# A change to a kernel

A Trainium2 kernel in raw Bass. Each change is traced through the code before it is run; then its result is given, and at the end why.

## The inputs

The reference program's inputs, by name, type and shape:

~~~text
x: float32 [6250, 256]
src: int32 [100000]
dst: int32 [100000]
L0_gnn_W_layer: float32 [256, 256]
L0_gnn_b_layer: float32 [256]
L0_gnn_w_a1: float32 [1, 256]
L0_gnn_b_a1: float32 [1]
L0_gnn_w_a2: float32 [1, 256]
L0_gnn_b_a2: float32 [1]
L0_mix_wq: float32 [256, 256]
L0_mix_bq: float32 [256]
L0_mix_wk: float32 [256, 256]
L0_mix_bk: float32 [256]
L0_mix_wv: float32 [256, 256]
L0_mix_bv: float32 [256]
L0_mix_wo: float32 [256, 256]
L0_mix_bo: float32 [256]
L0_ffn_W_fx: float32 [256, 512]
L0_ffn_b_fx: float32 [512]
L0_ffn_W_x: float32 [256, 512]
L0_ffn_b_x: float32 [512]
L0_ffn_W_slice: float32 [64, 64]
L0_ffn_b_slice: float32 [64]
L0_ffn_W_q: float32 [64, 64]
L0_ffn_W_k: float32 [64, 64]
L0_ffn_W_v: float32 [64, 64]
L0_ffn_W_out: float32 [512, 256]
L0_ffn_b_out: float32 [256]
L0_ffn_temperature: float32 [1, 8, 1, 1]
~~~

## The kernel

This version passes the check below. Parts that the changes do not touch are left out, as marked.

~~~python
from contextlib import ExitStack
import concourse.bass as bass
from concourse import mybir
F32 = mybir.dt.float32
I32 = mybir.dt.int32
BF16 = mybir.dt.bfloat16
F16 = mybir.dt.float16
ALU = mybir.AluOpType
ACT = mybir.ActivationFunctionType
AX = mybir.AxisListType.X
N = 6250
D = 256
E = 100000
R = 125
RP = 126
T = N // R
DC = D // 128
JW = 784
JF = E // 128
BW = 56
NB = JW // BW
SB = 7
NS = JW // SB
SPB = BW // SB
HW = BW // 2
GPB = SPB // 2
GS = 8
# ... lines 28 to 30 left out
CH = Q * 128
CHG = CH // GS
ITEMS = T + (E + NB * T * (GS - 1) // 1) // CH
U = 3
TAIL = T % U or U
ITEMS += (TAIL - ITEMS) % U
MIN_ROUNDS, MAX_ROUNDS = (T - TAIL) // U, (ITEMS - TAIL) // U
# ... lines 38 to 40 left out
HEADS = 8
HD = D // HEADS
FH = 8
G = 64
INNER = FH * G
# ... lines 46 to 48 left out
NORM_EPS = 1e-6
SLICE_SCALE = G ** -0.5
class Arena:
    def __init__(self, tensor, start, end):
        self.tensor, self.at, self.end = tensor, start, end
    def take(self, partitions, *shape, dtype=F32):
        n = 1
        for s in shape:
            n *= s
        words = n if dtype in (F32, I32) else (n + 1) // 2
        assert self.at + words <= self.end, (self.at, words, self.end)
        ap = self.tensor[0:partitions, self.at:self.at + words]
        self.at += words
        if dtype != F32:
            ap = ap.bitcast(dtype)
        if len(shape) == 2:
            ap = ap.rearrange("p (a b) -> p a b", a=shape[0])
        if len(shape) == 3:
            ap = ap.rearrange("p (a b c) -> p a b c", a=shape[0], b=shape[1])
        return ap
def bass_gps(nc, x, src, dst, gnn_W, gnn_b, gnn_wa1, gnn_ba1, gnn_wa2, gnn_ba2,
# ... lines 70 to 72 left out
    with ctx:
        def sem(name):
            return ctx.enter_context(nc.semaphore(name))
        def row(v):
            return v.rearrange("(a d) -> a d", a=1)
        psum = ctx.enter_context(nc.psum_tensor("psum", [128, 8 * 512], F32))
        bank = [psum[:, 512 * i:512 * (i + 1)] for i in range(8)]
        X = ctx.enter_context(nc.sbuf_tensor("X", [R, T, D], F32))
        BIG_W = T * INNER
        REST_W = 14400
        big = ctx.enter_context(nc.sbuf_tensor("big", [128, BIG_W], F32))
# ... lines 84 to 89 stand in the diff
        ones = keep.take(128, 128)
        iota_r = keep.take(128, 128)
        A12 = keep.take(R, T, 2)
        item_tile = keep.take(1, ITEMS + 1, dtype=I32)
        was_last = keep.take(128, ITEMS + 2)
        is_last = was_last[:, 1:ITEMS + 2]
        job_of = keep.take(1, T, dtype=I32)
        slice_norm = keep.take(128, IC)
        is_same = keep.take(R, ITEMS + 1)
# ... lines 99 to 104 stand in the diff
            marker = a.take(128, 2 * NS - 1, dtype=F16)
# ... lines 106 to 127 left out
            shared_at = a.at
# ... lines 129 to 134 left out
            low, high = p.take(128, JW, dtype=I32), p.take(128, JW, dtype=I32)
# ... lines 136 to 143 left out
            total, chunks, base_of = p.take(128, T), p.take(128, T), p.take(128, T)
# ... lines 145 to 151 stand in the diff
            empty = b.take(128, Q, 2, dtype=I32)
            low2, high2 = b.take(128, JW, 2, dtype=F16), b.take(128, JW, 2, dtype=F16)
            later = b.at
            b = Arena(big, 0, T * INNER)
            cmp = b.take(128, ITEMS, T)
            edges_in, x_in, slots_empty = sem("edges_in"), sem("x_in"), sem("slots_empty")
            pool_made, empty_made, pads = sem("pool_made"), sem("empty_made"), sem("pads")
            rk, flags = sem("rank_step"), sem("flags")
            hot_done, counted, summed = sem("hot_done"), sem("counted"), sem("block_sums")
            masks, coded, csum_made, first_made = sem("masks"), sem("coded"), sem("csum_made"), sem("first_made")
            table_part, offsets_made, table_ready, starts_psum = sem("table_part"), sem("offsets_made"), sem("table_ready"), sem("starts_psum")
            ranked, chosen, selected = sem("ranked"), sem("chosen"), sem("selected")
            ints, hot_pos, moved_made, placed_psum = (sem(n) for n in ("ints", "hot_pos", "moved_made", "placed_psum"))
            unpacked, segs, slots_ready, edges_ready = sem("unpacked"), sem("segs"), sem("slots_ready"), sem("edges_ready")
            stats = a.take(R, T, 6)
            mean, var, rstd, shift = a.take(R, T), a.take(R, T), a.take(R, T), a.take(R, T)
            xn, ht = a.take(R, 2, D + 1), a.take(R, 2, TW)
# ... lines 169 to 175 stand in the diff
            W = b.take(128, DC, D)
            WT = b.take(128, DC, D)
            gb_all = b.take(R, D)
            wa = b.take(128, DC, 2)
            va = b.take(128, DC, 2)
# ... lines 181 to 197 stand in the diff
            va_psum, va_done, stats_done, std_done = sem("va_psum"), sem("va_done"), sem("stats_done"), sem("std_done")
            xn_done, xnT_psum, xnT_done = sem("xn_done"), sem("xnT_psum"), sem("xnT_done")
            av_psum, av_done, table_out = sem("av_psum"), sem("av_done"), [sem("table_out0"), sem("table_out1")]
            k_psum, kb_done, km_done, ke_done, ks_done = (sem(n) for n in ("k_psum", "kb_done", "km_done", "ke_done", "ks_done"))
# ... lines 202 to 209 stand in the diff
                    for to, of in ((srci, src), (dsti, dst)):
                        sp.dma_start(to[:, 0:JF], of[0:128 * JF].rearrange("(p j) -> p j", p=128)).then_inc(edges_in, 16)
                    sp.wait_ge(pads, 2)
                    with nc.allow_non_contiguous_dma(reason="the last edges, one a partition"):
                        for to, of in ((srci, src), (dsti, dst)):
                            sp.dma_start(to[0:E - 128 * JF, JF:JF + 1],
                                         of[128 * JF:E].rearrange("(p a) -> p a", a=1)).then_inc(edges_in, 16)
                    sp.wait_ge(empty_made, 1)
# ... lines 218 to 221 left out
                    for lo, hi in ((0, 112), (112, R)):
                        sp.dma_start(X[lo:hi], xv[lo:hi]).then_inc(x_in, 16)
# ... lines 224 to 227 left out
                    loads = [(wq, chunked(mix_wq)), (wk, chunked(mix_wk)), (wv, chunked(mix_wv)), (wo, chunked(mix_wo)),
                             (W, chunked(gnn_W)), (wa[:, :, 0], column(gnn_wa1.rearrange("a d -> (a d)"))),
# ... lines 230 to 236 stand in the diff
                    assert len(loads) == 15
                    with sp.Fori(0, T // 2) as k:
                        for u in range(2):
# ... lines 240 to 247 stand in the diff
                    pool.memset(dsti[:, JF:JW], 0).then_inc(pads, 1)
                    pool.iota(iota_i, [[1, 128]], base=0, channel_multiplier=0).then_inc(pool_made, 1)
                    pool.iota(iota2_i, [[1, ITEMS]], base=0, channel_multiplier=0).then_inc(pool_made, 1)
                    pool.iota(group_id_i, [[128, GC]], base=0, channel_multiplier=1).then_inc(pool_made, 1)
                    pool.memset(empty, 0).then_inc(empty_made, 1)
                    pool.memset(marker, 0.0).then_inc(pool_made, 1)
                    pool.memset(ident, 0.0).then_inc(pool_made, 1)
                    pool.memset(ones, 1.0).then_inc(pool_made, 1)
# ... lines 256 to 258 left out
                    pool.affine_select(out=ident, in_=ident, compare_op=ALU.not_equal, fill=1.0, base=0,
                                       pattern=[[-1, 128]], channel_multiplier=1).then_inc(pool_made, 1)
                    pool.affine_select(out=before, in_=before, compare_op=ALU.is_gt, fill=0.0, base=0,
                                       pattern=[[1, 128]], channel_multiplier=-1).then_inc(pool_made, 1)
# ... lines 263 to 268 left out
                    pool.affine_select(out=by_block, in_=by_block, compare_op=ALU.is_ge, fill=0.0, base=0,
                                       pattern=[[-SPB, NB], [0, SPB]], channel_multiplier=1).then_inc(masks, 1)
                    pool.wait_ge(masks, 4)
                    pool.affine_select(out=by_block, in_=by_block, compare_op=ALU.is_ge, fill=0.0, base=SPB - 1,
                                       pattern=[[SPB, NB], [0, SPB]], channel_multiplier=-1).then_inc(masks, 1)
                    before_b = blocks_before.rearrange("k (b s) -> k b s", s=SPB)
                    pool.affine_select(out=before_b, in_=before_b, compare_op=ALU.is_gt, fill=0.0, base=0,
                                       pattern=[[SPB, NB], [0, SPB]], channel_multiplier=-1).then_inc(masks, 1)
                    pool.affine_select(out=block_first, in_=block_first, compare_op=ALU.not_equal, fill=1.0, base=0,
                                       pattern=[[-SPB, NB]], channel_multiplier=1).then_inc(masks, 1)
                    pool.wait_ge(masks, 5)
                    pool.affine_select(out=earlier, in_=in_block, compare_op=ALU.is_gt, fill=0.0, base=0,
                                       pattern=[[1, NS]], channel_multiplier=-1).then_inc(masks, 1)
                    pool.wait_ge(slots_empty, 16)
                    for n in range(NB):
# ... lines 284 to 286 left out
                        for c in range(GC):
                            pool.indirect_dma_start(
                                groups, bass.IndirectOffsetOnAxis(ap=slot_buf[:, u, c:c + 1], axis=0),
                                edge_buf[:, u, c * GS:(c + 1) * GS, :].rearrange("p k w -> p (k w)"), None
                            ).then_inc(scattered[u], 16)
# ... lines 292 to 303 stand in the diff
                        return ap.rearrange("p j t -> p (j t)")
# ... lines 305 to 375 left out
                    def turn(t, u):
                        pe.wait_ge(xn_done, t + 1)
                        for c in range(DC):
                            mm = pe.transpose(bank[0][:, c * R:(c + 1) * R], xn[:, u, c * 128:(c + 1) * 128],
                                              ident[0:R, 0:R])
                        mm.then_inc(xnT_psum, 1)
# ... lines 382 to 428 left out
                    pe.wait_ge(head_done, 4)
                    for c in range(DC):
# ... lines 431 to 434 left out
                        mm = pe.matmul(o, bv[:, c * 128:(c + 1) * 128], ksum[:, c * 128:(c + 1) * 128],
                                       start=False, stop=True)
                    mm.then_inc(head_psum, 1)
                    pe.wait_ge(head_done, 8)
# ... lines 439 to 467 stand in the diff
                    pe.matmul(bank[3][:, 0:1], ones[0:1, :], mins[0:1, 1:2], start=True, stop=True).then_inc(head_psum, 1)
                @block.scalar
                def _(act):
                    act.wait_ge(stats_done, 2)
                    act.activation(rstd, var, ACT.Sqrt).then_inc(std_done, 1)
                    def turned(t, u):
                        act.wait_ge(xnT_psum, t + 1)
                        act.copy(xnT[:, u].rearrange("p c r -> p (c r)"), bank[0][:, 0:DC * R]).then_inc(xnT_done, 1)
                    def k_and_q(t, u, ahead):
                        if ahead:
                            act.wait_ge(q_psum, t)
                            turned(t + 1, 1 - u)
                        act.wait_ge(km_done, t + 1)
                        act.activation(km, km, ACT.Exp).then_inc(ke_done, 1)
                        act.wait_ge(q_done, t)
                        act.wait_ge(qm_done, 2 * t + 2)
                        for c in range(DC):
                            act.activation(qr[:, c, :], bank[3][:, c * R:(c + 1) * R], ACT.Relu,
                                           bias=bq[:, c:c + 1]).then_inc(qe_done, 1)
                        act.activation(qm.rearrange("p c r -> p (c r)"), qm.rearrange("p c r -> p (c r)"),
                                       ACT.Exp).then_inc(qe_done, 1)
# ... lines 489 to 495 left out
                def _(dve):
                    n = [0]
                    def step(ins):
                        n[0] += 1
                        ins.then_inc(rk, 1)
                        dve.wait_ge(rk, n[0])
# ... lines 502 to 708 left out
                    dve.tensor_copy(WT.rearrange("p c n -> p (c n)"), bank[1][:, :]).then_inc(va_done, 1)
# ... lines 710 to 716 stand in the diff
                        dve.wait_ge(k_psum, t + 1)
                        dve.tensor_tensor(kb, bank[2][0:R, 0:D], bk, ALU.add).then_inc(kb_done, 1)
                        dve.wait_ge(kb_done, t + 1)
                        dve.tensor_scalar(km, kb, 0.0, None, ALU.min).then_inc(km_done, 1)
                        dve.wait_ge(h_psum, t + 1)
                        dve.tensor_tensor(ht[:, u, 0:D], bank[4 + u][0:R, 0:D], gb_all, ALU.add).then_inc(h_done, 1)
                        dve.wait_ge(q_psum, t + 1)
                        dve.wait_ge(q_done, t)
                        for c in range(DC):
                            dve.tensor_scalar(qm[:, c, :], bank[3][:, c * R:(c + 1) * R], bq[:, c:c + 1], 0.0,
                                              ALU.add, ALU.min).then_inc(qm_done, 1)
# ... lines 728 to 734 stand in the diff
                            t = 2 * k + u
# ... lines 736 to 794 stand in the diff
            b = Arena(big, 0, BIG_W)
# ... lines 796 to 812 left out
            zero_row = a.take(1, 512)
# ... lines 814 to 828 left out
            base, base_left = a.take(R, T), a.take(R, T)
# ... lines 830 to 838 left out
            TURNS = [range(g, min(g + 8, Q)) for g in range(0, Q, 8)]
# ... lines 840 to 852 stand in the diff
            y_done, yT_psum, yT_done, l_psum, l_top, l_sub, l_exp, l_tot, l_inv, sw_done, sum_psum, swT_done, sw_out, ln_step, norm_done = (
                sem(n) for n in ("y_done", "yT_psum", "yT_done", "l_psum", "l_top", "l_sub", "l_exp", "l_tot", "l_inv",
                                 "sw_done", "sum_psum", "swT_done", "sw_out", "ln_step", "norm_done"))
            log_done, rs_done, swT_psum = sem("log_done"), sem("rs_done"), sem("swT_psum")
            with nc.Block() as block:
                @block.sync
                def _(sp):
                    with nc.allow_non_contiguous_dma(reason="columns of small vectors"):
                        sp.dma_start(Wx, W_x.rearrange("(c p) n -> p c n", p=128)).then_inc(fw_in, 16)
                        sp.dma_start(Wsl, W_slice).then_inc(fw_in, 16)
                        sp.dma_start(bx, b_x.rearrange("(h j) -> j h", h=FH)).then_inc(fw_in, 16)
                        sp.dma_start(bsl, row(b_slice).to_broadcast([128, G])).then_inc(fw_in, 16)
                        sp.dma_start(temp, temperature.rearrange("a h b c -> (a b c) h").to_broadcast([128, FH])
                                     ).then_inc(fw_in, 16)
                    more = sp.value_load(rounds, min_val=MIN_ROUNDS, max_val=MAX_ROUNDS)
                    view = groups[0:DUMP].rearrange("g w -> (g w)").rearrange("(c p f) -> c p f", p=128, f=2 * Q)
                    def load(i, u):
# ... lines 870 to 882 stand in the diff
                    def gather(k, u):
# ... lines 884 to 902 left out
                def _(pe):
                    more = pe.value_load(rounds, min_val=MIN_ROUNDS, max_val=MAX_ROUNDS)
# ... lines 905 to 928 left out
                    def turn(i, u):
                        pe.wait_ge(s_rows, i + 1)
                        for g, qs in enumerate(TURNS):
                            pe.wait_ge(s_turned, NG * i + g + 1)
                            for j, q in enumerate(qs):
                                mm = pe.transpose(bank16[g][:, j * 128:(j + 1) * 128], O[:, u, q, 0:R], ident16)
                            mm.then_inc(v_turned, 1)
# ... lines 936 to 956 left out
                    def turn_y(n, u):
                        pe.wait_ge(y_done, n + 1)
                        pe.wait_ge(swT_done, n)
                        for c in range(DC):
                            mm = pe.transpose(bank[bF][:, c * R:(c + 1) * R], y[:, u, c * 128:(c + 1) * 128],
                                              ident[0:R, 0:R])
                        mm.then_inc(yT_psum, 1)
# ... lines 964 to 975 left out
                    def tokens(n, u):
                        for c in range(IC):
# ... lines 978 to 1005 stand in the diff
                    tokens(last, TAIL % U)
                    turn_y(last + 1, (TAIL + 1) % U)
                    logits(last + 1)
                    turn_weights(last + 1)
                    tokens(last + 1, (TAIL + 1) % U)
                    for b in range(2):
                        mm = pe.matmul(bank[bSum + b][:, :], zero_row[:, 0:128], zero_row, start=False, stop=True,
                                       skip_group_check=True)
                    mm.then_inc(sum_psum, 1)
                    pe.wait_ge(sum_psum, last + 3)
                @block.scalar
                def _(act):
                    act.preload_act_table_set("natural_log_exp_and_others")
                    more = act.value_load(rounds, min_val=MIN_ROUNDS, max_val=MAX_ROUNDS)
# ... lines 1020 to 1032 left out
                    def turned_y(n):
                        act.wait_ge(yT_psum, n + 1)
                        act.wait_ge(l_psum, n)
                        act.copy(yT.rearrange("p c r -> p (c r)"), bank[bF][:, 0:DC * R]).then_inc(yT_done, 1)
# ... lines 1037 to 1042 stand in the diff
                        act.wait_ge(norm_done, n)
                        act.copy(swT.rearrange("p c r -> p (c r)"), bank[bF][:, 0:IC * RP]).then_inc(swT_done, 1)
                        act.wait_ge(swT_done, n + 1)
                        act.dma_start(sw_store[bass.ds(n, 1)].rearrange("c p f -> (c p) f"),
# ... lines 1047 to 1052 left out
                    def normalise(i, u):
# ... lines 1054 to 1056 left out
                        act.activation(y[:, u], X[:, tile, :], ACT.Identity, bias=shift2, scale=scale2).then_inc(y_done, 1)
                    def step(i, u, ahead):
                        act.wait_ge(s_small, SM * i + SM)
                        act.activation(fade, mo, ACT.Exp).then_inc(s_fade, 1)
                        turned_y(i)
                        act.wait_ge(s_z, SZ * i + SZ)
                        act.activation(weight, z, ACT.Exp).then_inc(s_exp, 1)
                        if ahead:
                            scores(i + 1, (u + 1) % U, 0)
                        soft_exp(i)
# ... lines 1067 to 1072 stand in the diff
                    turned(0)
# ... lines 1074 to 1077 left out
                    with act.Fori(MIN_ROUNDS - 1, more) as k:
# ... lines 1079 to 1082 left out
                    last = U * more + TAIL
# ... lines 1084 to 1092 left out
                def _(dve):
                    more = dve.value_load(rounds, min_val=MIN_ROUNDS, max_val=MAX_ROUNDS)
# ... lines 1095 to 1099 left out
                    dve.memset(top, 0.0).then_inc(half_used[2], 1)
# ... lines 1101 to 1106 stand in the diff
                    dve.memset(ident_one[:, R:RP], 1.0).then_inc(fw_done, 1)
                    dve.tensor_copy(ident_one[:, 0:R], ident[0:R, 0:R]).then_inc(fw_done, 1)
                    dve.memset(AGG, 0.0).then_inc(s_fin, 1)
                    dve.tensor_copy(ident16, ident).then_inc(s_set, 1)
                    dve.memset(left, 0.0).then_inc(s_turned, NG)
                    dve.tensor_copy(row_id, iota_r[:, 1:RP + 1]).then_inc(s_fin, 1)
                    dve.tensor_scalar(base, A12[:, :, 0], a2min[0:R], None, ALU.add).then_inc(s_base, 1)
                    dve.wait_ge(s_base, 1)
                    dve.tensor_copy(base_parts[:, :, 0], base).then_inc(s_base, 1)
# ... lines 1116 to 1157 left out
                    def add_sums(i, done, count):
                        dve.wait_ge(done, count)
                        dve.scalar_tensor_tensor(AGG, AGG, keepf, bank[bAgg][0:R, 0:D + 1], ALU.mult,
                                                 ALU.add).then_inc(s_agg, 1)
                        dve.wait_ge(s_agg, SA * i + 1)
                        dve.tensor_scalar(sinv, AGG[:, D:D + 1], 1e-30, None, ALU.max).then_inc(s_agg, 1)
                        dve.wait_ge(s_agg, SA * i + 2)
# ... lines 1165 to 1173 stand in the diff
                        dve.wait_ge(s_x, i + 1)
                        soft_total(i)
                        dve.bn_stats(stat, X[:, tile, :]).then_inc(ln_step, 1)
                        dve.wait_ge(ln_step, SL * i + 1)
                        soft_inverse(i)
                        dve.bn_aggr(mv, stat).then_inc(ln_step, 1)
                        soft_divide(i)
                        dve.wait_ge(ln_step, SL * i + 2)
                        dve.tensor_scalar(ve, mv[:, 1:2], LN_EPS, None, ALU.add).then_inc(ln_step, 1)
                        if keep:
                            dve.wait_ge(s_fade, i + 1)
                        dve.tensor_tensor(keepf, fade, is_same[:, bass.ds(i, 1)], ALU.mult).then_inc(s_fin, 1)
# ... lines 1186 to 1239 left out
                    def maxima(i):
# ... lines 1241 to 1247 stand in the diff
                        small(1, dve.tensor_tensor(tops[:, 1:2], tops[:, 0:1], is_same[:, bass.ds(i, 1)], ALU.mult))
                        dve.wait_ge(s_mostT, i + 1)
                        small(2, dve.tensor_reduce(tops[:, 0:1], bank[bMost][0:R, 0:128], AX, ALU.max))
                        small(3, dve.tensor_tensor(tops[:, 0:1], tops[:, 0:1], tops[:, 1:2], ALU.max))
                        small(4, dve.tensor_scalar(zs, tops, base[:, bass.ds(tile, 1)], None, ALU.add))
                        small(5, dve.scalar_tensor_tensor(ls, zs, 0.01, zs, ALU.mult, ALU.max))
                        dve.tensor_tensor(mo, ls[:, 1:2], ls[:, 0:1], ALU.subtract).then_inc(s_small, 1)
                        dve.tensor_copy(parts[:, 0, 1:2], ls[:, 0:1]).then_inc(s_parts, 1)
                        dve.wait_ge(s_parts, 4 * i + 2)
                        small(7, dve.tensor_tensor(left, ls[:, 0:1], parts[:, 0, 1:2], ALU.subtract))
# ... lines 1258 to 1263 stand in the diff
                                          ALU.add).then_inc(s_cme, 1)
# ... lines 1265 to 1272 left out
                    def weigh(i, u):
                        dve.wait_ge(s_exp, i + 1)
# ... lines 1275 to 1313 stand in the diff
                    soft_total(last + 1)
                    soft_inverse(last + 1)
# ... lines 1316 to 1322 stand in the diff
        with ExitStack() as _:
            a = Arena(rest, after_m2, REST_W)
            tok, tokT = a.take(128, IC, D + 1), a.take(128, DC, INNER)
            normT = a.take(1, INNER)
# ... lines 1327 to 1395 left out
                    def step(ins):
                        n[0] += 1
                        ins.then_inc(ad, 1)
                        dve.wait_ge(ad, n[0])
# ... lines 1400 to 1492 left out
~~~

## The check

Each version is built for the chip and then run in the instruction-level simulator with its race detector on. The run must end, and the outputs must be finite and agree with the reference within bounds. A version can fail by a data race, a semaphore race, a deadlock, NaN or inf, wrong values, a read of memory that it has not written, or a refusal by the build. The simulator fills memory that was never written with NaN and refuses most reads of bytes that still belong to an earlier tile.

## Change 1, to the kernel above

~~~diff
--- before.py
+++ after.py
@@ -84,6 +84,7 @@
         rest = ctx.enter_context(nc.sbuf_tensor("rest", [128, REST_W], F32))
         table = nc.dram_tensor("node_table", [N, TW], F32, kind="Internal").ap()
         sw_store = nc.dram_tensor("slice_weights", [ITEMS + 2, 128, IC * RP], F32, kind="Internal").ap()
+        q_store = nc.dram_tensor("query_features", [T, 128, DC * R], F32, kind="Internal").ap()
         groups = nc.dram_tensor("edge_groups", [DUMP + NB * 1024, 2 * GS], I32, kind="Internal").ap()
         keep = Arena(rest, 0, REST_W)
         ident = keep.take(128, 128)
@@ -99,6 +100,11 @@
         rounds = keep.take(1, 1, dtype=I32)
         a2min = keep.take(128, 1)
         rest_at = keep.at
+        MIX_AT = REST_W - DC * D - DC * HEADS - D
+        high = Arena(rest, MIX_AT, REST_W)
+        M = high.take(128, DC, D)
+        head_sums = high.take(128, DC, HEADS)
+        head_rows = high.take(HEADS, D)
         with ExitStack() as _:
             a = Arena(rest, rest_at, REST_W)
             before16, ident16s = a.take(128, 128, dtype=F16), a.take(128, 128, dtype=F16)
@@ -145,7 +151,7 @@
             chunks_i = p.take(128, T, dtype=I32)
             blk_dump = p.take(NS, 1)
             blk_sum = p.take(NS, NB)
-            a = Arena(rest, shared_at, REST_W)
+            a = Arena(rest, shared_at, MIX_AT)
             b = Arena(big, 0, T * INNER)
             hot = b.take(128, JW, T, dtype=F16)
             weights_at = b.at
@@ -169,7 +175,7 @@
             xnT = a.take(128, 2, DC, R)
             kb, km, ks = a.take(R, D), a.take(R, D), a.take(R, D)
             qm, qr = a.take(128, DC, R), a.take(128, DC, R)
-            qn = a.take(128, DC, R)
+            qt = a.take(128, 2, DC, R)
             mins = a.take(128, 4)
             b = Arena(big, later, BIG_W)
             wq, wk, wv, wo = (b.take(128, DC, D) for _ in range(4))
@@ -181,17 +187,14 @@
             bq, gb = b.take(128, DC), b.take(128, DC)
             ba, ca = b.take(128, 2), b.take(128, 2)
             bk = b.take(R, D)
-            bv, bo = b.take(1, D), b.take(1, D)
+            bv, bo = b.take(1, D), b.take(R, D)
             zero_row = a.take(1, 512)
-            b = Arena(big, 0, weights_at)
-            QT = b.take(128, DC, N)
+            b = Arena(big, ITEMS * T, weights_at)
             same_head = b.take(128, 128)
             kx = b.take(128, DC, D + 1)
             kxT = b.take(128, DC, D)
             ksum = b.take(1, D)
             kvT = b.take(128, DC, 128)
-            M = b.take(128, DC, D)
-            B = b.take(128, DC, 128)
             weights_in, mix_made, ra = sem("weights_in"), sem("mix_made"), sem("dve_setup_step")
             scattered = [sem("scattered0"), sem("scattered1")]
             h_psum, h_done = sem("h_psum"), sem("h_done")
@@ -202,8 +205,7 @@
             q_psum, qm_done, qe_done, q_done = (sem(n) for n in ("q_psum", "qm_done", "qe_done", "q_done"))
             kx_psum = sem("kx_psum")
             head_psum, head_done = sem("head_psum"), sem("head_done")
-            norm_psum, norm_eps, norm_inv, qn_done = (sem(n) for n in ("norm_psum", "norm_eps", "norm_inv", "qn_done"))
-            mix_psum, mixed = sem("mix_psum"), sem("mixed")
+            q_out, bo_added = [sem("q_out0"), sem("q_out1")], sem("bo_added")
             with nc.Block() as block:
                 @block.sync
                 def _(sp):
@@ -230,7 +232,7 @@
                              (wa[:, :, 1], column(gnn_wa2.rearrange("a d -> (a d)"))), (bq, column(mix_bq)),
                              (gb, column(gnn_b)), (ba[:, 0:1], row(gnn_ba1).to_broadcast([128, 1])),
                              (ba[:, 1:2], row(gnn_ba2).to_broadcast([128, 1])),
-                             (gb_all, row(gnn_b).to_broadcast([R, D])), (bk, row(mix_bk).to_broadcast([R, D])), (bv, row(mix_bv)), (bo, row(mix_bo))]
+                             (gb_all, row(gnn_b).to_broadcast([R, D])), (bk, row(mix_bk).to_broadcast([R, D])), (bv, row(mix_bv)), (bo, row(mix_bo).to_broadcast([R, D]))]
                     with nc.allow_non_contiguous_dma(reason="columns of small vectors"):
                         for to, of in loads:
                             sp.dma_start(to, of).then_inc(weights_in, 16)
@@ -240,8 +242,12 @@
                             t = 2 * k + u
                             sp.wait_ge(h_done, t + 1)
                             sp.dma_start(table[bass.ds(t * R, R), :], ht[:, u]).then_inc(table_out[u], 16)
+                            sp.wait_ge(q_done, t + 1)
+                            sp.dma_start(q_store[bass.ds(t, 1)].rearrange("c p f -> (c p) f"),
+                                         qt[:, u].rearrange("p c r -> p (c r)")).then_inc(q_out[u], 16)
                     for u in range(2):
                         sp.wait_ge(table_out[u], 16 * (T // 2))
+                        sp.wait_ge(q_out[u], 16 * (T // 2))
                 @block.gpsimd
                 def _(pool):
                     pool.memset(srci[:, JF:JW], T * R).then_inc(pads, 1)
@@ -292,12 +298,24 @@
                     pool.wait_ge(edges_ready, 2 * NB)
                     pool.memset(zero_row, 0.0).then_inc(mix_made, 1)
                     pool.memset(same_head, 0.0).then_inc(mix_made, 1)
-                    pool.wait_ge(mix_made, 2)
+                    pool.memset(head_rows, 1.0).then_inc(mix_made, 1)
+                    pool.memset(head_sums, 0.0).then_inc(mix_made, 1)
+                    pool.wait_ge(mix_made, 4)
                     for h in range(128 // HD):
                         pool.memset(same_head[h * HD:(h + 1) * HD, h * HD:(h + 1) * HD], 1.0).then_inc(mix_made, 1)
-                    pool.wait_ge(mix_made, 2 + 128 // HD)
+                    pool.wait_ge(mix_made, 4 + 128 // HD)
+                    pool.affine_select(out=head_rows, in_=head_rows, compare_op=ALU.is_ge, fill=0.0, base=0,
+                                       pattern=[[1, D]], channel_multiplier=-HD).then_inc(mix_made, 1)
+                    pool.wait_ge(mix_made, 5 + 128 // HD)
+                    pool.affine_select(out=head_rows, in_=head_rows, compare_op=ALU.is_ge, fill=0.0, base=HD - 1,
+                                       pattern=[[-1, D]], channel_multiplier=HD).then_inc(mix_made, 1)
+                    pool.wait_ge(weights_in, 16 * 15)
+                    for t in range(T):
+                        pool.wait_ge(xn_done, t + 1)
+                        pool.tensor_tensor(X[:, t, :], X[:, t, :], bo, ALU.add).then_inc(bo_added, 1)
                     for u in range(2):
                         pool.wait_ge(scattered[u], 16 * GC * (NB // 2))
+                    pool.wait_ge(bo_added, T)
                 @block.tensor
                 def _(pe):
                     def flat(ap):
@@ -439,29 +457,6 @@
                     for c in range(DC):
                         mm = pe.matmul(bank[3][:, c * D:(c + 1) * D], kvT[:, c, :], wo[:, c, :], start=True, stop=True)
                     mm.then_inc(head_psum, 1)
-                    pe.wait_ge(head_done, 9)
-                    def norms(t, u):
-                        for c in range(DC):
-                            mm = pe.matmul(bank[3 * u][:, c * R:(c + 1) * R], B[:, c, :], QT[:, c, bass.ds(t * R, R)],
-                                           start=True, stop=True)
-                        mm.then_inc(norm_psum, 1)
-                    def mix(t):
-                        pe.wait_ge(mixed, t)
-                        pe.wait_ge(qn_done, t + 1)
-                        for c in range(DC):
-                            pe.matmul(bank[1][0:R, 0:D], qn[:, c, :], M[:, c, :], start=c == 0, stop=False)
-                        pe.matmul(bank[1][0:R, 0:D], ones[0:1, 0:R], bo, start=False, stop=True).then_inc(mix_psum, 1)
-                    norms(0, 0)
-                    with pe.Fori(0, T // 2 - 1) as k:
-                        for u in range(2):
-                            t = 2 * k + u
-                            pe.wait_ge(norm_eps, t)
-                            norms(t + 1, 1 - u)
-                            mix(t)
-                    pe.wait_ge(norm_eps, T - 2)
-                    norms(T - 1, 1)
-                    mix(T - 2)
-                    mix(T - 1)
                     pe.wait_ge(head_done, 10)
                     pe.transpose(bank[2][0:1, 0:R], mins[0:R, 0:1], ident[0:R, 0:R]).then_inc(head_psum, 1)
                     pe.wait_ge(head_done, 11)
@@ -710,7 +705,7 @@
                     def normalise(t, u):
                         dve.tensor_scalar(xn[:, u, 0:D], X[:, t, :], rstd[:, bass.ds(t, 1)], shift[:, bass.ds(t, 1)],
                                           ALU.mult, ALU.add).then_inc(xn_done, 1)
-                    def k_and_q(t, u):
+                    def k_and_q(t, u, stored):
                         dve.wait_ge(av_psum, t + 1)
                         dve.tensor_tensor(A12[:, t, :], bank[1][0:R, 0:2], ca[0:R], ALU.add).then_inc(av_done, 1)
                         dve.tensor_tensor(ht[:, u, D + 1:D + 2], bank[1][0:R, 1:2], ca[0:R, 1:2], ALU.add).then_inc(av_done, 1)
@@ -728,7 +723,8 @@
                         dve.wait_ge(ke_done, t + 1)
                         dve.scalar_tensor_tensor(ks, kb, 0.0, km, ALU.max, ALU.add).then_inc(ks_done, 1)
                         dve.wait_ge(qe_done, 3 * t + 3)
-                        dve.tensor_tensor(QT[:, :, bass.ds(t * R, R)], qr, qm, ALU.add).then_inc(q_done, 1)
+                        dve.wait_ge(q_out[u], stored)
+                        dve.tensor_tensor(qt[:, u], qr, qm, ALU.add).then_inc(q_done, 1)
                     normalise(0, 0)
                     with dve.Fori(0, T // 2 - 1) as k:
                         for u in range(2):
@@ -736,59 +732,36 @@
                             dve.wait_ge(table_out[1 - u], 16 * k + (16 if u else 0))
                             dve.wait_ge(kx_psum, t)
                             normalise(t + 1, 1 - u)
-                            k_and_q(t, u)
+                            k_and_q(t, u, 16 * k)
                     dve.wait_ge(table_out[1], 16 * (T // 2 - 1))
                     dve.wait_ge(kx_psum, T - 2)
                     normalise(T - 1, 1)
-                    k_and_q(T - 2, 0)
+                    k_and_q(T - 2, 0, 16 * (T // 2 - 1))
                     dve.wait_ge(kx_psum, T - 1)
-                    k_and_q(T - 1, 1)
+                    k_and_q(T - 1, 1, 16 * (T // 2 - 1))
                     dve.wait_ge(head_psum, 1)
                     for c in range(DC):
                         dve.tensor_copy(kx[:, c, :], bank[6 + c][:, 0:D + 1]).then_inc(head_done, 1)
                     dve.wait_ge(head_psum, 2)
                     dve.tensor_copy(kxT.rearrange("p c n -> p (c n)"), bank[0][:, :]).then_inc(head_done, 1)
                     dve.tensor_copy(ksum, bank[1][0:1, 0:D]).then_inc(head_done, 1)
-                    dve.wait_ge(mix_made, 2 + 128 // HD)
+                    dve.wait_ge(mix_made, 6 + 128 // HD)
                     dve.wait_ge(head_psum, 3)
                     for c in range(DC):
                         dve.tensor_tensor(kvT[:, c, :], bank[2][:, c * 128:(c + 1) * 128], same_head,
                                           ALU.mult).then_inc(head_done, 1)
                     for c in range(DC):
-                        dve.tensor_scalar(B[:, c, :], same_head, kx[:, c, D:D + 1], None, ALU.mult).then_inc(head_done, 1)
+                        n_heads = HEADS // DC
+                        dve.tensor_scalar(head_sums[:, c, n_heads * c:n_heads * (c + 1)], same_head[:, 0:128:HD],
+                                          kx[:, c, D:D + 1], None, ALU.mult).then_inc(head_done, 1)
                     dve.wait_ge(head_psum, 4)
                     dve.tensor_copy(M.rearrange("p c n -> p (c n)"), bank[3][:, :]).then_inc(head_done, 1)
-                    def inverses(t, u):
-                        dve.wait_ge(norm_psum, t + 1)
-                        dve.wait_ge(qn_done, t)
-                        dve.tensor_scalar(qr.rearrange("p c r -> p (c r)"), bank[3 * u][:, 0:DC * R], NORM_EPS, None,
-                                          ALU.add).then_inc(norm_eps, 1)
-                        dve.wait_ge(norm_eps, t + 1)
-                        dve.reciprocal(qr, qr).then_inc(norm_inv, 1)
-                    def divide(t):
-                        dve.wait_ge(norm_inv, t + 1)
-                        dve.tensor_tensor(qn, QT[:, :, bass.ds(t * R, R)], qr, ALU.mult).then_inc(qn_done, 1)
-                    def add(t):
-                        dve.wait_ge(mix_psum, t + 1)
-                        dve.tensor_tensor(X[:, t, :], X[:, t, :], bank[1][0:R, 0:D], ALU.add).then_inc(mixed, 1)
-                    inverses(0, 0)
-                    divide(0)
-                    with dve.Fori(0, T // 2 - 1) as k:
-                        for u in range(2):
-                            t = 2 * k + u
-                            inverses(t + 1, 1 - u)
-                            add(t)
-                            divide(t + 1)
-                    inverses(T - 1, 1)
-                    add(T - 2)
-                    divide(T - 1)
-                    add(T - 1)
                     dve.tensor_reduce(mins[0:R, 0:1], A12[:, :, 1], AX, ALU.min).then_inc(head_done, 1)
                     dve.wait_ge(head_psum, 5)
                     dve.tensor_reduce(mins[0:1, 1:2], bank[2][0:1, 0:R], AX, ALU.min).then_inc(head_done, 1)
                     dve.wait_ge(head_psum, 6)
                     dve.tensor_scalar(a2min, bank[3][:, 0:1], -1.0, None, ALU.add).then_inc(head_done, 1)
-        a = Arena(rest, rest_at, REST_W)
+        a = Arena(rest, rest_at, MIX_AT)
         M2 = a.take(128, IC, D)
         after_m2 = a.at
         with ExitStack() as _:
@@ -840,13 +813,22 @@
             NG = len(TURNS)
             assert NG == 3
             bT, bMost, bAgg, bSum, bF = (0, 1, 2), 3, 4, 5, 7
+            bMix = bT[2]
+            q_in = a.take(128, U, DC, R)
+            qn = a.take(128, DC, R)
+            norm, norm_inv = a.take(R, HEADS), a.take(R, HEADS)
+            normT = a.take(HEADS, R)
+            NORM_AT, TURN_AT, MIXED_AT = 64, 128, 256
+            q_here = [sem(f"q_here{u}") for u in range(U)]
+            norm_psum, norm_eps, norm_rec, normT_psum, normT_done, inv_psum, qn_done, mix_psum, mixed = (sem(n) for n in (
+                "norm_psum", "norm_eps", "norm_rec", "normT_psum", "normT_done", "inv_psum", "qn_done", "mix_psum", "mixed"))
             item_in, half_gathered, rest_gathered, half_used, used = ([sem(f"{n}{u}") for u in range(U)] for n in (
                 "item_in", "half_gathered", "rest_gathered", "half_used", "used"))
             (s_set, s_score, s_rows, s_v, s_most, s_mostT, s_small, s_parts, s_fade, s_turned, s_cm, s_cme, s_z, s_exp, s_w,
-             s_agg, s_x, s_stat, s_fin, s_local, s_base) = (sem(n) for n in (
+             s_agg, s_x, s_fin, s_local, s_base) = (sem(n) for n in (
                  "set_up", "scored", "rows_marked", "v_built", "most_done", "most_turned", "small_step", "parts_done",
                  "fade_done", "own_turned", "cm_psum", "cm_copied", "z_step", "exp_done", "w_built", "agg_step", "x_added",
-                 "stat_done", "final_step", "local_copied", "base_step"))
+                 "final_step", "local_copied", "base_step"))
             v_turned, marked, s_temp = sem("v_turned"), sem("marked"), sem("temp_step")
             mark = a.take(1, 1)
             SM, SZ, SA, SL = 7, 4, 4, 7
@@ -870,13 +852,21 @@
                         sp.wait_ge(s_score, 3 * i)
                         sp.dma_start(item[:, u, :], view[bass.ds(i, 1)].rearrange("c p f -> (c p) f")
                                      ).then_inc(item_in[u], 16)
+                    def load_q(m, v):
+                        tile = sp.value_load(item_tile[0:1, bass.ds(m, 1)], min_val=0, max_val=T - 1)
+                        sp.wait_ge(qn_done, m)
+                        sp.dma_start(q_in[:, v].rearrange("p c r -> p (c r)"),
+                                     q_store[bass.ds(tile, 1)].rearrange("c p f -> (c p) f")).then_inc(q_here[v], 16)
                     for i in range(SURE):
                         load(i, i % U)
+                        load_q(i + 1, (i + 1) % U)
                     with sp.Fori(MIN_ROUNDS - 1, more) as k:
                         for u in range(U):
                             load(U * k + u, u)
+                            load_q(U * k + u + 1, (u + 1) % U)
                     for u in range(TAIL):
                         load(U * more + u, u)
+                        load_q(U * more + u + 1, (u + 1) % U)
                 @block.gpsimd
                 def _(pool):
                     more = pool.value_load(rounds, min_val=MIN_ROUNDS, max_val=MAX_ROUNDS)
@@ -978,28 +968,60 @@
                             mm = pe.matmul(bank[bSum + c // 2][:, (c % 2) * D:(c % 2 + 1) * D], L[:, c * 128:(c + 1) * 128],
                                            y[:, u, :], start=False, stop=False, skip_group_check=True)
                         mm.then_inc(sum_psum, 1)
-                    def step(i, u, ahead):
+                    def norms(m, v, k):
+                        pe.wait_ge(q_here[v], 16 * (k + 1))
+                        pe.wait_ge(mixed, m)
+                        for c in range(DC):
+                            mm = pe.matmul(bank[bMix][0:R, NORM_AT:NORM_AT + HEADS], q_in[:, v, c, :], head_sums[:, c, :],
+                                           start=c == 0, stop=c == DC - 1)
+                        mm.then_inc(norm_psum, 1)
+                    def turn_inverse(m, ahead):
+                        pe.wait_ge(norm_rec, m)
+                        if ahead:
+                            pe.wait_ge(s_turned, NG * m + 2 * NG)
+                        pe.transpose(bank[bMix][0:HEADS, TURN_AT:TURN_AT + R], norm_inv, ident[0:R, 0:R]
+                                     ).then_inc(normT_psum, 1)
+                    def spread_inverse(m):
+                        pe.wait_ge(normT_done, m)
+                        for c in range(DC):
+                            mm = pe.matmul(bank[bMix][:, MIXED_AT + c * R:MIXED_AT + (c + 1) * R],
+                                           head_rows[:, c * 128:(c + 1) * 128], normT, start=True, stop=True)
+                        mm.then_inc(inv_psum, 1)
+                    def mix(m):
+                        pe.wait_ge(qn_done, U + m)
+                        for c in range(DC):
+                            mm = pe.matmul(bank[bMix][0:R, MIXED_AT:MIXED_AT + D], qn[:, c, :], M[:, c, :], start=c == 0,
+                                           stop=c == DC - 1)
+                        mm.then_inc(mix_psum, 1)
+                    def step(i, u, k, ahead):
+                        v = (u + 1) % U
                         spread(i)
                         logits(i)
+                        norms(i + 1, v, k)
                         if ahead:
-                            turn(i + 1, (u + 1) % U)
+                            turn(i + 1, v)
                         sum_edges(i, u, GROUPS[:3])
+                        turn_inverse(i + 1, ahead)
                         turn_weights(i)
                         sum_edges(i, u, GROUPS[3:])
+                        spread_inverse(i + 1)
                         if ahead:
                             turn_largest(i + 1)
                         tokens(i, u)
-                        turn_y(i + 1, (u + 1) % U)
+                        mix(i + 1)
+                        turn_y(i + 1, v)
                     turn_y(0, 0)
+                    pe.matmul(bank[bMix][0:R, MIXED_AT:MIXED_AT + D], zero_row[:, 0:R], zero_row[:, 0:D], start=True,
+                              stop=True).then_inc(mix_psum, 1)
                     turn(0, 0)
                     turn_largest(0)
                     for i in range(SURE):
-                        step(i, i % U, True)
+                        step(i, i % U, i // U, True)
                     with pe.Fori(MIN_ROUNDS - 1, more) as k:
                         for u in range(U):
-                            step(U * k + u, u, True)
+                            step(U * k + u, u, k, True)
                     for u in range(TAIL):
-                        step(U * more + u, u, u < TAIL - 1)
+                        step(U * more + u, u, more, u < TAIL - 1)
                     last = U * more + TAIL
                     logits(last)
                     turn_weights(last)
@@ -1037,6 +1059,9 @@
                     def soft_exp(n):
                         act.wait_ge(l_sub, n + 1)
                         act.activation(L, L, ACT.Exp).then_inc(l_exp, 1)
+                    def turned_inverse(m):
+                        act.wait_ge(normT_psum, m)
+                        act.copy(normT, bank[bMix][0:HEADS, TURN_AT:TURN_AT + R]).then_inc(normT_done, 1)
                     def keep_weights(n):
                         act.wait_ge(swT_psum, n + 1)
                         act.wait_ge(sw_out, 16 * n)
@@ -1067,6 +1092,7 @@
                         if ahead:
                             turned(i + 1)
                             scores(i + 1, (u + 1) % U, 1)
+                        turned_inverse(i + 1)
                         keep_weights(i)
                         root(i)
                         normalise(i, (u + 1) % U)
@@ -1101,6 +1127,7 @@
                     dve.memset(zero_row, 0.0).then_inc(fw_done, 1)
                     dve.memset(slice_norm, 0.0).then_inc(s_set, 1)
                     dve.memset(cm_e, 0.0).then_inc(s_set, 1)
+                    dve.memset(norm, 0.0).then_inc(qn_done, U)
                     dve.memset(y[:, 0], 0.0).then_inc(y_done, 1)
                     dve.memset(bias3, 0.0).then_inc(fw_done, 1)
                     dve.memset(ones3, 1.0).then_inc(fw_done, 1)
@@ -1165,9 +1192,29 @@
                         dve.reciprocal(sinv, sinv).then_inc(s_agg, 1)
                         dve.wait_ge(s_agg, SA * i + 3)
                         dve.tensor_tensor(sinv_last, sinv, is_last[0:R, bass.ds(i, 1)], ALU.mult).then_inc(s_agg, 1)
-                    def add_x(i, keep=True):
-                        tile = dve.value_load(item_tile[0:1, bass.ds(i, 1)], min_val=0, max_val=T - 1)
+                    def tile_of(i):
+                        return dve.value_load(item_tile[0:1, bass.ds(i, 1)], min_val=0, max_val=T - 1)
+                    def inverse_norms(m, ahead):
+                        dve.wait_ge(norm_psum, m)
+                        if ahead:
+                            dve.wait_ge(v_turned, NG * m + NG)
+                        dve.tensor_scalar(norm, bank[bMix][0:R, NORM_AT:NORM_AT + HEADS], NORM_EPS, None, ALU.add
+                                          ).then_inc(norm_eps, 1)
+                        dve.wait_ge(norm_eps, m)
+                        dve.reciprocal(norm_inv, norm).then_inc(norm_rec, 1)
+                    def scale_q(m, v):
+                        dve.wait_ge(inv_psum, m)
+                        dve.tensor_tensor(qn.rearrange("p c r -> p (c r)"), q_in[:, v].rearrange("p c r -> p (c r)"),
+                                          bank[bMix][:, MIXED_AT:MIXED_AT + DC * R], ALU.mult).then_inc(qn_done, 1)
+                    def mix_in(i, tile):
+                        dve.wait_ge(mix_psum, i + 1)
                         dve.wait_ge(y_done, i + 1)
+                        dve.wait_ge(s_x, i)
+                        dve.scalar_tensor_tensor(X[:, tile, :], bank[bMix][0:R, MIXED_AT:MIXED_AT + D],
+                                                 is_last[0:R, bass.ds(i, 1)], X[:, tile, :], ALU.mult,
+                                                 ALU.add).then_inc(mixed, 1)
+                    def add_x(i, tile, keep=True):
+                        dve.wait_ge(mixed, i + 1)
                         dve.wait_ge(s_agg, SA * i + SA)
                         dve.scalar_tensor_tensor(X[:, tile, :], AGG[:, 0:D], sinv_last, X[:, tile, :], ALU.mult,
                                                  ALU.add).then_inc(s_x, 1)
@@ -1241,7 +1288,7 @@
                         def small(j, ins):
                             ins.then_inc(s_small, 1)
                             dve.wait_ge(s_small, SM * i + j)
-                        tile = dve.value_load(item_tile[0:1, bass.ds(i + 1, 1)], min_val=0, max_val=T - 1)
+                        tile = tile_of(i + 1)
                         dve.wait_ge(s_fade, i)
                         dve.wait_ge(s_cm, i)
                         dve.tensor_copy(parts[:, :, 0], base_parts[:, tile, :]).then_inc(s_parts, 1)
@@ -1258,6 +1305,7 @@
                         dve.tensor_copy(parts[:, 1, 1:2], left).then_inc(s_parts, 1)
                         dve.wait_ge(s_parts, 4 * i + 3)
                         dve.tensor_tensor(parts[:, 2, 1:2], left, parts[:, 1, 1:2], ALU.subtract).then_inc(s_parts, 1)
+                        return tile
                     def exponents(i, u):
                         dve.wait_ge(s_cm, i + 1)
                         dve.tensor_reduce(cm_e, bank[bMost][:, 128:128 + 6 * Q].rearrange("p (q s w) -> p q w s", q=Q, s=3), AX,
@@ -1275,39 +1323,49 @@
                         for q in range(Q):
                             dve.tensor_scalar(P[:, u, q, :], O[:, u, q, 0:R], weight[:, q:q + 1], None,
                                               ALU.mult).then_inc(s_w, 1)
-                    def step(i, u, k, ahead):
+                    def step(i, u, k, ahead, tile=None):
                         v, kv = (u + 1) % U, k + 1 if u == U - 1 else k
-                        maxima(i)
+                        if tile is None:
+                            tile = tile_of(i)
+                        following = maxima(i)
                         if ahead:
                             mark_rows(i + 1, v, kv)
+                        mix_in(i, tile)
                         exponents(i, u)
                         if ahead:
                             scores(i + 1, v, kv, 0)
                         add_sums(i, used[(u - 1) % U], k + 1 if u == 0 else k + 2)
                         soft_below(i)
+                        inverse_norms(i + 1, ahead)
                         weigh(i, u)
                         if ahead:
                             scores(i + 1, v, kv, 1)
-                        add_x(i)
+                        add_x(i, tile)
                         if ahead:
                             largest(i + 1)
                         add_norm(i)
                         finish_norm(i)
+                        scale_q(i + 1, v)
+                        return following
                     mark_rows(0, 0, 0)
                     scores(0, 0, 0, 0)
                     scores(0, 0, 0, 1)
                     largest(0)
+                    tile = None
                     for i in range(SURE):
-                        step(i, i % U, i // U, True)
+                        tile = step(i, i % U, i // U, True, tile)
                     with dve.Fori(MIN_ROUNDS - 1, more) as k:
+                        tile = None
                         for u in range(U):
-                            step(U * k + u, u, k, True)
+                            tile = step(U * k + u, u, k, True, tile)
+                    tile = None
                     for u in range(TAIL):
-                        step(U * more + u, u, more, u < TAIL - 1)
+                        tile = step(U * more + u, u, more, u < TAIL - 1, tile)
                     last = U * more + TAIL
+                    mix_in(last, tile)
                     soft_below(last)
                     add_sums(last, used[TAIL - 1], more + 2)
-                    add_x(last, False)
+                    add_x(last, tile, False)
                     add_norm(last)
                     finish_norm(last)
                     soft_below(last + 1)
@@ -1316,7 +1374,7 @@
                     soft_divide(last + 1)
                     dve.wait_ge(sw_out, 16 * last + 32)
                     add_norm(last + 1)
-        SW_GROUP = 5
+        SW_GROUP = 10
         SW = big[:, 0:T * IC * RP].rearrange("p (t c r) -> p t c r", t=T, c=IC)
         sw_in = [sem(f"sw_in{i}") for i in range(T // SW_GROUP)]
         bSum = 5
~~~

### Trace

1. Hunks in order.
- Adds DRAM `q_store`, and `M`, `head_sums`, `head_rows` at the top of `rest` from `MIX_AT` = 14400-512-16-256 = 13616.
- The setup arena `a` now ends at `MIX_AT`. `qn` becomes `qt` (two slots), and `bo` is [R, D].
- `QT` and `B` go, and the small tiles start at `ITEMS * T` in `big`.
- Adds `q_out` and `bo_added`; drops the old norm and mix semaphores.
- SP stores `qt`. Pool builds `head_rows` and zeroes `head_sums`, then adds `bo` to X.
- PE and DVE lose the old mix loops.
- Main block: bank 2 becomes `bMix`, and `q_in`, `qn`, `norm`, `norm_inv`, `normT` are added. SP gains `load_q`; PE gains `norms`, `turn_inverse`, `spread_inverse`, `mix`; ACT gains `turned_inverse`; DVE gains `inverse_norms`, `scale_q`, `mix_in`.
- `tile` is passed between steps, `s_stat` is dropped, and `SW_GROUP` becomes 10.

2. Does the query store reuse `qt` safely? At t=2k+u DVE waits `q_out[u]` >= 16*k, and exactly k stores have used that slot: 0 at t=0, 16 at t=2, 16*24 at t=48 and t=49. SP waits `q_done` t+1 before each store and both `q_out` at 16*25 at the end, so all of `q_store` has landed before the next block.

3. Can the new SP wait stall DVE? At tile t DVE needs `table_out` only up to t-1. SP issues that table store after `h_done` t, while `q_done` t-1 comes earlier in DVE's own stream. No cycle.

4. Mask counts. `mix_made`: four memsets (4), four squares (8), `affine_select` (9), the second (10). Pool waits 8 and 9 between them, and DVE waits 6+4 = 10. `head_rows[h, j]` keeps j-32h >= 0 and 31-j+32h >= 0, which is head h. `head_sums[:, c, 4c:4c+4]` takes columns 0, 32, 64, 96 of `same_head` times `kx[:, c, D]`: the same sums as `B`, once per head. The `head_sums` memset is covered by the wait at 10.

5. `head_done` still counts 2+1+1+2+2+1 = 9 after M, then 10 and 11. PE's removed wait at 9 is subsumed by its wait at 10, before it overwrites bank 2. Bank 3 is written after 11, past the M copy.

6. Does Pool's X add race? `normalise(t)` is the printed reader of `X[:, t, :]`, after the statistics. Pool waits `xn_done` t+1, and `weights_in` 240 for `bo` on all R partitions. `wait_ge(bo_added, T)` ends its stream. Both operands are SBUF, legal for Pool.

7. Space. `hot` ends at 784*50/2 = 19600 = `weights_at`. The small tiles need 128+514+512+256+256 = 1666 words above `ITEMS*T`, far below it. In the main block `a` loses 784 words and gains 750+250+16+125 = 1141. The rest of that sum lies in left-out lines, so no total can be formed. Semaphores: 3+3+9 added, 6+1+5 removed, net +3; the full count cannot be formed either.

8. Query index. `add_x(i)` uses `item_tile[i]` while `maxima(i)` uses `item_tile[i+1]`, so slot 0 is a dummy. `load_q(m)` with m=i+1 matches `mix_in(m)`, its tile and `is_last[m]`. `mix_in(0)` reads the zero matmul. The final `mix_in(last, tile)` gets `following` = `item_tile[last]`. After each `tile = None` the tile is reloaded from entry i.

9. `q_in` slots. `qn_done` starts at 3. `load_q(m)` waits m, so scale_q(m-3) has finished; for m=4 that is `scale_q(1)`, giving 4. `norms` waits `q_here[v]` 16(k+1): i=0 has m=1, v=1, first load; i=2 has m=3, v=0, first load; i=3 has m=4, v=1, second load at 32. All match, as does the tail with k=`more`.

10. Do the writes inside bank 2 overlap? Turn group 2 writes (Q-16)*128 bf16, or (Q-16)*64 words from word 0. `NORM_AT` = 64 is safe only for Q=17. `NG == 3` permits 17 to 24, and Q's definition is left out, so this is not decided here. The other ranges are 128..252, 256..505 and 256..511, inside 512 words.

11. Accumulation bits. The Trainium skill's PSUM page says a first matmul clears bits over the whole bank in its quadrants, while data stay. Each pair in `norms` and `mix` is consecutive on PE, and `spread_inverse` uses start=True on both. No open group is cut.

12. Bank 2 PE write against reads.
- `norms(i+1)` waits `mixed` i+1, after DVE's `mix_in(i)`. ACT's reads of item i ended by the previous `turn_inverse` wait, s_turned 3i+6. For i=0 that rests on `spread(0)`, left out.
- `turn(i+1)` follows; DVE reads norm only after `v_turned` 3m+3.
- `turn_inverse` waits `norm_rec` m and s_turned 3m+6.
- `spread_inverse` waits `normT_done`.
- `mix` waits `qn_done` 3+m.

Every printed write is closed in steady state.

13. Are reads on two engines ordered? `inverse_norms` on DVE and `turned(i+1)` on ACT both start from `v_turned` and may read bank 2 together. The PSUM page says reads against reads in one bank and quadrant collide on silicon. No printed line orders these two; whether the race detector counts two reads is not stated. An open risk.

14. Deadlock in step i. DVE: `maxima`, `mix_in` (mix_psum i+1 and y_done i+1, both from step i-1), `exponents`, `inverse_norms`, `weigh`. PE: `norms` needs `mix_in`; `turn` needs `mark_rows(i+1)`, already issued; `sum_edges` needs `weigh`; `turn_inverse` needs ACT's `turned(i+1)`, which ACT issues before `turned_inverse`. `scale_q` needs `spread_inverse`, and PE's `mix` comes after `scale_q`. With ahead=False both extra waits vanish. No cycle in the printed lines.

15. Small tiles. `norm` is rewritten after `norm_psum` m, which follows PE's wait on `norm_rec` m-1. `norm_inv`, `normT` and `qn` are each rewritten behind a later PE semaphore. `add_x` lost its `y_done` wait, but `mix_in` holds it and `add_x` waits `mixed` i+1. `mix_in` has one PSUM tensor, one SBUF tensor and an SBUF scalar: legal.

16. Weighing. Counts, indices and arithmetic close. What remains is the two-engine read of bank 2, Q, and the unseen space and semaphore totals. The riskiest new access is the DVE read of `bank[bMix]` at `NORM_AT` against PE's `turn`, closed by `dve.wait_ge(v_turned, NG * m + NG)`. The forecast is a pass, with a bank conflict the likeliest failure.

Verdict before the run: it passes the check (chance of passing: 72 in 100).

### Result

The version failed with a data race.

~~~text
PsumBankConflict: PSUM bank conflict (core 0): Activation READ(psum) and the earlier DVE READ(psum) both use PSUM bank 2, partitions 0-31, and nothing orders them: the earlier instruction is DVE instruction #1154 and engine Activation is only synchronized with DVE instructions through #1153.
Prior Instruction I-16155 : DVE TensorScalarPtr wait:S[v_turned]>=6 out=[dt.float32@rest_set+8591:[[14400, 125], [1, 8]]] in=[dt.float32@psum_set+1088:[[4096, 125], [1, 8]], 0.000001] op0=AluOpType.add reverse0=False op1=AluOpType.bypass reverse1=False apply_transpose=False is_tensor_scalar_addr=False is_scalar_tensor_tensor=False is_tensor_tensor_scan=False negate_second_output=False  update:S[norm_eps]++1
Current Instruction I-12470 : ACT TensorCopy wait:S[v_turned]>=6 out=[dt.bfloat16@big_set+47540:[[51200, 125], [1, 128]]] in=[dt.bfloat16@psum_set+2048:[[8192, 125], [1, 128]]]  update:S[own_turned]++1
~~~

## Trying a fix

Step 13 found it: for m = 1, `inverse_norms` (DVE #1154, output word 8591, read at PSUM word 1088) and `turned(1)` on Activation both wait only for `v_turned` 6, then read bank 2. DVE must wait for the `s_turned` counts of those copies.

~~~diff
--- before.py
+++ after.py
@@ -1198,5 +1198,5 @@
                         dve.wait_ge(norm_psum, m)
                         if ahead:
-                            dve.wait_ge(v_turned, NG * m + NG)
+                            dve.wait_ge(s_turned, NG * m + 2 * NG)
                         dve.tensor_scalar(norm, bank[bMix][0:R, NORM_AT:NORM_AT + HEADS], NORM_EPS, None, ALU.add
                                           ).then_inc(norm_eps, 1)
~~~

The memset gives `s_turned` 3 and each item adds 3, so item m ends at 3m+6; that count also implies `v_turned` 3m+3, keeping PE's `turn` ordered. ACT reaches `turned(i + 1)` after `s_z` and `l_sub`, both served before `inverse_norms`, so no printed cycle appears. The risks are a left-out wait in ACT's `scores` or `turned` on something from `weigh(i)`, and a later fault that this one hid, such as space or values. Chance of passing: 77 in 100.

The patched version passed the check.

The run confirms that the wait on `s_turned` removes the report and brings no deadlock or wrong value; the patched version was not run on a chip. It cures the fault. That each item adds three rests partly on the left-out `turned`. DVE's `inverse_norms`, and `weigh(i, u)` behind it, give up their overlap with ACT's copies. The `s_turned` wait in `turn_inverse` now looks redundant.

## Why change 1 failed

The Trainium skill's PSUM page decides it: two engines may not use one bank and quadrant at once, two reads and disjoint columns included. In the printed lines before the change, DVE had no read of bank 2 inside the item loop, so PE's handshake with ACT sufficed.

A chip would be harmed if the reads overlap: that page measured `PSUM_COLLISION` and wrong data for ScalarE and VectorE reads, disjoint columns included. This kernel on a chip: not run.

The trace in hindsight. Step 13 found the exact pair and no ordering line, then left it open because "whether the race detector counts two reads is not stated". The check does not name bank conflicts, but the page that step cited calls two such reads a hardware error, and no printed line ordered them. Those two facts supported a forecast of failure. The placement of `pe.wait_ge(s_turned, NG * m + 2 * NG)` in `turn_inverse` was a further sign: it held back only PE, after DVE's read. Step 16 named a bank conflict as the likeliest failure, yet ranked DVE's read against PE's `turn` as the riskiest access. `dve.wait_ge(v_turned, NG * m + NG)` does close that pair, but it does not order DVE against ACT.

Step 10's question about Q is answered by the message: one 128-element block in group 2 means that Q is 17, so the columns do not overlap.

To carry over. When a change puts new data into a PSUM bank already in use, check every pair of engines on that bank and quadrant, reads against reads and disjoint columns too. Two readers on different engines are not ordered by being released by the same PE semaphore: one must wait for the other's completion, directly or through another engine.
